# A change to a kernel

A Trainium2 kernel in raw Bass. Each change is traced through the code before it is run; then its result is given, and at the end why.

## The inputs

The reference program's inputs, by name, type and shape:

~~~text
L0_attn_x: float32 [8, 512, 128]
L0_attn_wq: float32 [128, 128]
L0_attn_wk: float32 [128, 128]
L0_attn_wv: float32 [128, 128]
L0_attn_wo: float32 [128, 128]
L0_attn_w1: float32 [128, 352]
L0_attn_w2: float32 [352, 128]
L0_attn_w3: float32 [128, 352]
L0_attn_ln1_g: float32 [128]
L0_attn_ln1_b: float32 [128]
L0_attn_ln2_g: float32 [128]
L0_attn_ln2_b: float32 [128]
L0_ffn_theta: float32 [128, 128]
L0_ffn_phi: float32 [128, 128]
L0_ffn_theta_noise: float32 [128, 128]
L0_ffn_phi_noise: float32 [128, 128]
~~~

## The kernel

This version passes the check below. Parts that the changes do not touch are left out, as marked.

~~~python
import math
import concourse.bass as bass
import concourse.mybir as mybir
import numpy as np
from contextlib import ExitStack
FP32 = mybir.dt.float32
BF16 = mybir.dt.bfloat16
ALU = mybir.AluOpType
ACT = mybir.ActivationFunctionType
AX = mybir.AxisListType.X
BATCH, SEQ, DIM = 8, 512, 128
HEADS = 16
HD = DIM // HEADS
HIDDEN = 352
P = 128
TILES = SEQ // P
PAIRS = HEADS // 2
QUADS = HEADS // 4
CHUNKS = [(0, 128), (128, 128), (256, 96)]
# ... lines 20 to 26 left out
SPLIT_ROWS = 16 * len(SLOTS_Q)
SHIFT_ROWS = SPLIT_ROWS + 1
K_DMAS, Q_DMAS = 16 * 3, 16 * 12
A_USES = 7
# ... lines 31 to 34 left out
def build(nc, x, cos_t, sin_t, wq, wk, wv, wo, w1, w2, w3, g1, b1, g2, b2,
          theta, phi, theta_n, phi_n, out):
    ctx = ExitStack()
    with ctx:
        def sb(name, shape, dt=FP32):
            return ctx.enter_context(nc.sbuf_tensor(name, shape, dt))
        def sem(name):
            return ctx.enter_context(nc.semaphore(name))
# ... lines 43 to 46 left out
        cos_sb = sb("cos_sb", [P, SEQ])
        sin_sb = sb("sin_sb", [P, SEQ])
        wqk = sb("wqk", [P, 4, P])
        wv_sb = sb("wv_sb", [P, P])
        wo_sb = sb("wo_sb", [P, P])
        w1_sb = sb("w1_sb", [P, HIDDEN])
        w3_sb = sb("w3_sb", [P, HIDDEN])
        w2_sb = sb("w2_sb", [P, 3, P])
        gb = sb("gb", [P, 4])
        raw = sb("raw", [P, 4, P])
        ang = sb("ang", [P, 2, P])
        turns = sb("turns", [P, 2, P])
# ... lines 59 to 75 left out
        n1T = sb("n1T", [P, SEQ])
        rot = sb("rot", [P, 2, 2, SEQ])
# ... lines 78 to 80 left out
        vaug = sb("vaug", [P, 2, TILES, HEADS, 32])
        qz = sb("qz", [P, 2, PAIRS, 2, SEQ], BF16)
        ks = sb("ks", [P, 2, PAIRS, SEQ], BF16)
# ... lines 84 to 98 left out
        n2T = sb("n2T", [P, SEQ])
        up = sb("up", [P, 3, SEQ])
        sg = sb("sg", [P, 5, SEQ])
        act_up = sb("act_up", [P, 3, SEQ])
        gated = sb("gated", [P, 3, SEQ])
        x2 = sb("x2", [P, TILES, P])
        n3 = sb("n3", [P, TILES, P])
        n3T = sb("n3T", [P, SEQ])
        t_sq = sb("t_sq", [P, TILES, 2 * P])
        t_z = sb("t_z", [P, TILES, P])
        x3 = sb("x3", [P, TILES, P])
        s_ps = ctx.enter_context(nc.psum_tensor("s_ps", [P, 3, 512], FP32))
        a_ps = ctx.enter_context(nc.psum_tensor("a_ps", [P, 2, 512], FP32))
# ... lines 112 to 120 stand in the diff
        spec_ready = sem("spec_ready")
        rot_ready = sem("rot_ready")
        x_in = sem("x_in")
        x_stats = sem("x_stats")
        x_mv = sem("x_mv")
        x_negm = sem("x_negm")
        x_lnvar = sem("x_lnvar")
        x_rstd = sem("x_rstd")
# ... lines 129 to 131 left out
        front_mm = sem("front_mm")
        front_dve = sem("front_dve")
# ... lines 134 to 174 left out
        tail_mm = sem("tail_mm")
        tail_dve = sem("tail_dve")
# ... lines 177 to 187 left out
        silu_u = sem("silu_u")
# ... lines 189 to 192 left out
        x2_rstd = sem("x2_rstd")
        n3_ready = sem("n3_ready")
        z2_ready = sem("z2_ready")
        lnz2 = sem("lnz2")
        mag2 = sem("mag2")
        x3_ready = sem("x3_ready")
        stored = sem("stored")
# ... lines 200 to 207 stand in the diff
            eng.sem_inc(waits_passed, 1)
        def batches(eng, first, body, tail):
            def peeled(b):
                body(b, b % 2, b + 2 <= last, b + 1 <= last, b >= 1, b >= 2)
            first()
            peeled(0)
            peeled(1)
            with eng.Fori(1, BATCH // 2 - 1) as pair:
                body(2 * pair, 0, True, True, True, True)
                body(2 * pair + 1, 1, True, True, True, True)
            peeled(last - 1)
            peeled(last)
# ... lines 220 to 234 stand in the diff
                    wait_alone(sp, x1_ready, f - 1)
                if not (isinstance(f, int) and f < 1):
                    wait_alone(sp, x_in, 16 * f)
                sp.dma_start(xt[:, p, :, :], x[f].rearrange("(t p) d -> p t d", p=P)).then_inc(x_in, 16)
            def stack(f, p):
                if not (isinstance(f, int) and f < 1):
                    wait_alone(sp, q_stacked, Q_DMAS * f)
                    wait_alone(sp, k_stacked, K_DMAS * f)
                def spill_q(part, s, n):
                    sp.wait_ge(s, n)
                    sp.dma_start(q_dram[part], parts[:, 0, part, :]).then_inc(q_spilled, 16)
                def spill_k(part, s, n):
                    sp.wait_ge(s, n)
                    sp.dma_start(k_dram[:, part], parts[:, 1, part, :]).then_inc(k_spilled, 16)
                def stack_q(part):
                    wait_alone(sp, q_spilled, 48 * f + 16 * (part + 1))
                    if part == 0 and not (isinstance(f, int) and f < 2):
                        sp.wait_ge(pv_done, 16 * (f - 1))
                    src = q_dram[part].rearrange("(s g d) n -> g d s n", g=2, d=HD)
                    for j in range(len(SLOTS_Q)):
                        for g in range(2) if SLOTS_Q[j] == part else ():
                            sp.dma_start(qz[16 * j + 8 * g:16 * j + 8 * g + 8, p, :, g, :], src[g]).then_inc(q_stacked, 16)
# ... lines 257 to 265 left out
                sp.wait_ge(k_spilled, 48 * (f + 1))
                for row, n in ((0, 3), (48, 2), (80, 1)):
                    sp.dma_start(ks[row:row + 16 * n, p, :, :],
                                 k_dram[:, 0:n].rearrange("s a r n -> (a r) s n")).then_inc(k_stacked, 16)
            def store(w):
                wait_alone(sp, x3_ready, w + 1)
                sp.dma_start(out[w].rearrange("(t p) d -> p t d", p=P), x3[:, :, :]).then_inc(stored, 16)
            def step(f, p):
                if not (isinstance(f, int) and f == last):
                    load_x(f + 1, 1 - p)
                stack(f, p)
# ... lines 277 to 282 stand in the diff
                step(2 * pair + 1, 1)
                step(2 * pair + 2, 0)
            step(last, 1)
            for w in range(BATCH - 3, BATCH):
                store(w)
            sp.wait_ge(stored, 16 * BATCH + 16)
        @block.gpsimd
        def _(pool):
# ... lines 291 to 298 stand in the diff
            nc.gpsimd.affine_select(out=causal_mask[:], in_=causal_mask[:], compare_op=ALU.is_ge, fill=NEG, base=0,
                                    pattern=[[0, 4], [-1, P]], channel_multiplier=1).then_inc(masks_made, 1)
            nc.gpsimd.affine_select(out=band_mask[:], in_=band_mask[:], compare_op=ALU.is_ge, fill=NEG, base=0,
                                    pattern=[[0, 2], [1, 2 * P]], channel_multiplier=-1).then_inc(consts_made, 1)
# ... lines 303 to 308 stand in the diff
                                                  ALU.add, ALU.mult)
                ins.then_inc(done, 1)
            def f_n0(f, p):
                pool.wait_ge(x_rstd, f + 1)
                wait_alone(pool, x_negm, f + 1)
                norm(n0, xt[:, p], f_negm[:, 0], f_rs[:, 0], n0_ready)
            def f_yn(f):
# ... lines 316 to 318 left out
            def f_y(f, p):
                norm(y[:, p], x1, f_negm[:, 1], f_rs[:, 1], y_ready)
                pool.wait_ge(y_ready, f + 1)
                nc.gpsimd.tensor_tensor(xy[:, p, :, :], x1[:, :, :], y[:, p, :, :], ALU.add).then_inc(xy_ready, 1)
            def f_rope(f, i):
                pool.wait_ge(front_dve, 6 * f + 3 + 2 * i)
                nc.gpsimd.tensor_tensor(roped[:, i, :], rot[:, i, 0, :], rot[:, i, 1, :], ALU.add).then_inc(roped_ready, 1)
            def f_resid_q(f):
                pool.wait_ge(high_ready, 2 * f + 1)
                nc.gpsimd.tensor_tensor(resid[:, 0, :], roped[:, 0, :], parts[:, 0, 0, :], ALU.subtract).then_inc(resid_q, 1)
            def f_low_q(f):
                pool.wait_ge(mid_ready, 2 * f + 1)
                pool.wait_ge(resid_q, f + 1)
                nc.gpsimd.tensor_tensor(parts[:, 0, 2, :], resid[:, 0, :], parts[:, 0, 1, :], ALU.subtract).then_inc(low_q, 1)
            def mask(b, s):
# ... lines 334 to 336 left out
                ins = nc.gpsimd.affine_select(out=own, in_=own, compare_op=ALU.is_ge, fill=0.0, base=0,
                                              pattern=[[0, 4], [1, P]], channel_multiplier=-1)
                if kt < 3:
                    nxt = prob[:, s % 4, :, :, P:2 * P].rearrange("p a g n -> p (a g) n")
                    ins = nc.gpsimd.affine_select(out=nxt, in_=nxt, compare_op=ALU.is_ge, fill=0.0, base=0,
                                                  pattern=[[0, 4], [-1, P]], channel_multiplier=1)
                ins.then_inc(masked, 1)
# ... lines 344 to 347 left out
            def t_u(w, c):
                pool.wait_ge(silu_s, 3 * w + c + 1)
                r = CHUNKS[c][1]
                nc.gpsimd.tensor_tensor(act_up[0:r, c, :], up[0:r, c, :], sg[0:r, 2 + c, :], ALU.mult).then_inc(silu_u, 1)
            def t_n3(w):
                pool.wait_ge(x2_rstd, w + 1)
                wait_alone(pool, x2_negm, w + 1)
# ... lines 355 to 360 stand in the diff
                f_resid_q(0)
                f_rope(0, 1)
                f_low_q(0)
                f_n0(1, 1)
            def body(b, p, has_early, has_front, has_tail, has_late):
                f, w = b + 1, b - 1
                for h in range(UNITS):
# ... lines 368 to 392 left out
            def tail():
                t_n3(last - 1)
                t_n2(last)
                for c in range(3):
                    t_u(last, c)
                t_n3(last)
            batches(pool, first, body, tail)
        @block.scalar
        def _(act):
            act.wait_ge(angles, 6)
            nc.scalar.activation(spec_w[:, 0:P], ang[:, 0, :], ACT.Sin).then_inc(spec_ready, 1)
            nc.scalar.activation(spec_w[:, P:2 * P], ang[:, 1, :], ACT.Sin).then_inc(spec_ready, 1)
            act.preload_act_table_set("natural_log_exp_and_others")
            def rsqrt(dst, tmp, var, lnsem, done, n):
                nc.scalar.activation(tmp, var, ACT.Ln, bias=eps_ap[:, 0:1]).then_inc(lnsem, 1)
                act.wait_ge(lnsem, n)
                nc.scalar.activation(dst, tmp, ACT.Exp, scale=-0.5).then_inc(done, 1)
            def magnitude(dst, tmp, z, lnsem, done, n):
                nc.scalar.activation(tmp, z, ACT.Ln, bias=eps_ap[:, 1:2]).then_inc(lnsem, 1)
                act.wait_ge(lnsem, n)
                nc.scalar.activation(dst, tmp, ACT.Exp, scale=0.5, bias=eps_ap[:, 2:3]).then_inc(done, 1)
# ... lines 414 to 416 left out
            def f_n0T(f):
                act.wait_ge(early_mm, 3 * f + 1)
                nc.scalar.activation(n0T[:, :], f_ps[:, :], ACT.Copy).then_inc(early_act, 1)
            def f_square(f, half):
                act.wait_ge(early_mm, 3 * f + 2 + half)
                nc.scalar.activation(f_sq[:, 2 * half:2 * half + 2, :].rearrange("p t n -> p (t n)"), f_ps[:, :],
# ... lines 423 to 426 left out
            def f_rs1(f):
                act.wait_ge(x1_mv, f + 1)
                rsqrt(f_rs[:, 1, :], f_ln[:, 1, :], f_mv[:, 1, :, 1], x1_lnvar, x1_rstd, f + 1)
            def f_rs2(f):
                act.wait_ge(vy_ready, f + 1)
                rsqrt(f_rs[:, 2, :], f_ln[:, 2, :], f_vyt[:, 1, :], vy_ln, vy_rstd, f + 1)
# ... lines 433 to 440 left out
            def maxT(a, c):
# ... lines 442 to 444 left out
                nc.scalar.activation(mxT[:, c % 2, :], a_ps[0:16, 1, 0:P], ACT.Copy, scale=-1.0).then_inc(maxT_out, 1)
            def shift(a, p, c):
                act.wait_ge(maxT_out, 4 * a + c + 1)
                dst = qz[SPLIT_ROWS:SHIFT_ROWS, p, 2 * c:2 * c + 2, :, :].rearrange("o s g n -> o (s g n)")
                act.dma_start(dst, mxT[:, c % 2, :]).then_inc(shift_in, 16)
            def exp(b, v):
# ... lines 451 to 455 left out
                bank = s_ps[:, v % 3, 0:2 * n].rearrange("p (g n) -> p g n", g=2)
                nc.scalar.activation(prob[:, (v // 2) % 4, v % 2, :, 0:n], bank, ACT.Exp, scale=SCALE).then_inc(exp_done, 1)
# ... lines 458 to 463 left out
            def t_sig(w, c):
                r = CHUNKS[c][1]
                act.wait_ge(tail_dve, 10 * w + 4 + c)
                nc.scalar.activation(sg[0:r, 0, :], up[0:r, c, :], ACT.Exp, scale=-1.0).then_inc(silu_e, 1)
# ... lines 468 to 474 left out
            def t_n3T(w):
                act.wait_ge(late_mm, 3 * w + 1)
                nc.scalar.activation(n3T[:, :], t_ps[:, :], ACT.Copy).then_inc(late_act, 1)
            def t_square(w, half):
                act.wait_ge(late_mm, 3 * w + 2 + half)
                nc.scalar.activation(t_sq[:, 2 * half:2 * half + 2, :].rearrange("p t n -> p (t n)"), t_ps[:, :],
                                     ACT.Square).then_inc(late_act, 1)
            def t_mag2(w):
                act.wait_ge(z2_ready, w + 1)
                magnitude(t_z[:, :, :], t_z[:, :, :], t_z[:, :, :], lnz2, mag2, w + 1)
            def first():
                for f in range(2):
                    f_rs0(f)
                    f_n0T(f)
# ... lines 489 to 503 stand in the diff
                    exp(b, h)
                    if h == 2 and has_tail:
                        o_copy(w, 3)
                    if h in (10, 18, 26):
                        o_copy(b, h // 8 - 1)
                    if h < 24 and h % 8 == MAXT_AT:
                        maxT(b, h // 8 + 1)
# ... lines 511 to 538 left out
                    if has_early:
# ... lines 540 to 547 left out
                        if h == 30:
                            f_rs1(b + 2)
                        if h == 31:
                            f_rs2(b + 2)
            def tail():
                o_copy(last, 3)
                t_n3T(last - 1)
                t_square(last - 1, 0)
                t_square(last - 1, 1)
                t_rs0(last)
                t_mag2(last - 1)
                for c in range(3):
                    t_sig(last, c)
                t_rs1(last)
                t_n3T(last)
                t_square(last, 0)
                t_square(last, 1)
                t_mag2(last)
# ... lines 566 to 599 stand in the diff
                ins.then_inc(s_st, 1)
                wait_alone(dve, s_st, n)
                for t in range(TILES):
                    ins = nc.vector.bn_aggr(mv[:, t, :], st[:, t, :])
                ins.then_inc(s_mv, 1)
                dve.wait_ge(s_mv, n)
                nc.vector.tensor_scalar(negm, mv[:, :, 0], -1.0, None, ALU.mult).then_inc(s_neg, 1)
            def f_stats0(f, p):
                dve.wait_ge(x_in, 16 * (f + 1))
                stats(xt[:, p], f_st[:, 0], f_mv[:, 0], f_negm[:, 0, :], x_stats, x_mv, x_negm, f + 1)
            def f_z1(f):
                dve.wait_ge(early_act, 3 * f + 3)
                nc.vector.tensor_tensor(f_z[:, :, :], f_sq[:, :, 0:P], f_sq[:, :, P:2 * P], ALU.add).then_inc(z1_ready, 1)
            def f_x1(f, p):
# ... lines 614 to 616 left out
                nc.vector.tensor_tensor(x1[:, :, :], xt[:, p, :, :], f_z[:, :, :], ALU.add).then_inc(x1_ready, 1)
                dve.wait_ge(x1_ready, f + 1)
                stats(x1, f_st[:, 1], f_mv[:, 1], f_negm[:, 1, :], x1_stats, x1_mv, x1_negm, f + 1)
            def f_vy(f):
                dve.wait_ge(x1_rstd, f + 1)
                nc.vector.tensor_tensor(f_vyt[:, 0, :], f_mv[:, 1, :, 1], f_rs[:, 1, :], ALU.mult).then_inc(vy_part, 1)
                dve.wait_ge(vy_part, f + 1)
                nc.vector.tensor_tensor(f_vyt[:, 1, :], f_vyt[:, 0, :], f_rs[:, 1, :], ALU.mult).then_inc(vy_ready, 1)
            def f_rs2(f):
                dve.wait_ge(vy_rstd, f + 1)
                nc.vector.tensor_tensor(f_rs[:, 3, :], f_rs[:, 1, :], f_rs[:, 2, :], ALU.mult).then_inc(rs2_ready, 1)
# ... lines 628 to 636 stand in the diff
                    dve.wait_ge(pv_done, 16 * (f - 1))
                nc.vector.tensor_copy(vaug[:, p, :, :, 0:HD].rearrange("p t h d -> p (t h) d"),
                                      f_ps[:, :].rearrange("p (a d) -> p a d", d=HD)).then_inc(front_dve, 1)
            def f_resid_k(f):
                dve.wait_ge(high_ready, 2 * f + 2)
                nc.vector.tensor_tensor(resid[:, 1, :], roped[:, 1, :], parts[:, 1, 0, :], ALU.subtract).then_inc(resid_k, 1)
            def f_low_k(f):
                dve.wait_ge(mid_ready, 2 * f + 2)
                nc.vector.tensor_tensor(parts[:, 1, 2, :], resid[:, 1, :], parts[:, 1, 1, :], ALU.subtract).then_inc(low_k, 1)
            def amax(a, c, j):
                dve.wait_ge(max_scores, A_USES * (4 * a + c) + j + 1)
                bank = a_ps[:, j % 2, :]
                if j == 0:
                    dst = mx[:, c % 2, :, :, 0]
                    src = bank.rearrange("p (s g n) -> p s g n", s=2, g=2)
                else:
                    t, pr = (j + 1) // 2, (j + 1) % 2
                    dst, src = mx[:, c % 2, pr, :, t], bank.rearrange("p (g n) -> p g n", g=2)
                nc.vector.tensor_reduce(dst, src, AX, ALU.max).then_inc(max_done, 1)
            def o_norm(b, c):
# ... lines 657 to 660 left out
                if c == 0 and not (isinstance(b, int) and b < 1):
                    dve.wait_ge(tail_mm, 10 * (b - 1) + 1)
                for t in range(TILES):
                    dst = attn[:, t, 32 * c:32 * c + 32].rearrange("p (h d) -> p h d", h=4)
                    ins = nc.vector.tensor_tensor(dst, oT[:, t, :, 0:HD],
                                                  rden[:, t, :].unsqueeze(2).to_broadcast([P, 4, HD]), ALU.mult)
                ins.then_inc(attn_done, 1)
            def t_attnT(w):
                dve.wait_ge(tail_mm, 10 * w + 1)
                nc.vector.tensor_copy(attnT[:, :], t_ps[:, :]).then_inc(tail_dve, 1)
            def t_h(w, p):
                wait_alone(dve, xy_ready, w + 1)
                dve.wait_ge(tail_mm, 10 * w + 2)
                nc.vector.tensor_tensor(h[:, :, :], t_ps[:, :].rearrange("p (t n) -> p t n", t=TILES),
                                        y[:, p, :, :], ALU.add)
                nc.vector.tensor_tensor(hx1[:, :, :], t_ps[:, :].rearrange("p (t n) -> p t n", t=TILES),
                                        xy[:, p, :, :], ALU.add).then_inc(tail_dve, 1)
                dve.wait_ge(tail_dve, 10 * w + 2)
                stats(h, t_st[:, 0], t_mv[:, 0], t_negm[:, 0, :], h_stats, h_mv, h_negm, w + 1)
# ... lines 680 to 694 stand in the diff
                    dve.wait_ge(x3_ready, w)
                nc.vector.tensor_tensor(x2[:, :, :], t_ps[:, :].rearrange("p (t n) -> p t n", t=TILES),
                                        hx1[:, :, :], ALU.add).then_inc(tail_dve, 1)
                dve.wait_ge(tail_dve, 10 * w + 10)
                stats(x2, t_st[:, 1], t_mv[:, 1], t_negm[:, 1, :], x2_stats, x2_mv, x2_negm, w + 1)
            def t_z2(w):
                dve.wait_ge(late_act, 3 * w + 3)
                nc.vector.tensor_tensor(t_z[:, :, :], t_sq[:, :, 0:P], t_sq[:, :, P:2 * P], ALU.add).then_inc(z2_ready, 1)
            def t_x3(w):
                dve.wait_ge(mag2, w + 1)
                dve.wait_ge(stored, 16 * w + 16)
# ... lines 706 to 728 stand in the diff
                    c, k = divmod(h, 8)
                    if c < 3 or has_front:
                        for j in (MAX_AT if c < 3 else MAX_AT_NEXT)[k]:
                            amax(*((b, c + 1) if c < 3 else (f, 0)), j)
                    if h == 3 and has_tail:
                        o_norm(w, 3)
                    if h in (11, 19, 27):
                        o_norm(b, h // 8 - 1)
                    if has_tail:
# ... lines 738 to 743 left out
                        if h in (11, 12, 13):
                            t_up(w, h - 11)
                        if h in (14, 16, 18):
                            t_gate(w, (h - 14) // 2)
# ... lines 748 to 754 left out
                    if has_front:
                        if h == 3:
                            f_n1T(f)
                        if h in (7, 8, 9, 10):
                            f_rot(f, (h - 7) // 2, (h - 7) % 2)
# ... lines 760 to 765 left out
                    if has_early:
# ... lines 767 to 772 left out
                        if h == 31:
                            f_vy(b + 2)
                            f_rs2(b + 2)
            def tail():
                o_norm(last, 3)
                t_attnT(last)
                t_h(last, last % 2)
                t_z2(last - 1)
# ... lines 781 to 789 stand in the diff
            batches(dve, first, body, tail)
# ... lines 791 to 801 stand in the diff
                ins.then_inc(done, 1)
            def spectral(dst, srcT, half, done):
                for i in range(2):
                    t = 2 * half + i
                    ins = mm(dst[:, i * 2 * P:(i + 1) * 2 * P], srcT[:, t * P:(t + 1) * P], spec_w[:, :],
                             start=True, stop=True)
                ins.then_inc(done, 1)
            def f_T0(f):
                pe.wait_ge(n0_ready, f + 1)
                if not (isinstance(f, int) and f < 1):
                    pe.wait_ge(front_dve, 6 * f)
                transposes(f_ps, n0, early_mm)
            def f_spec(f, half):
                pe.wait_ge(early_act, 3 * f + 1 + half)
                spectral(f_ps, n0T, half, early_mm)
            def f_T1(f):
# ... lines 818 to 826 stand in the diff
                    ins = mm(f_ps[:, t * P:(t + 1) * P], n1T[:, t * P:(t + 1) * P], wv_sb[:, :], start=True, stop=True)
                ins.then_inc(front_mm, 1)
            def amax(a, p, c, j):
                quad = 4 * a + c
                if c == 0 and j == 0:
                    pe.wait_ge(k_stacked, K_DMAS * (a + 1))
                    pe.wait_ge(q_stacked, Q_DMAS * (a + 1))
                first_ever = isinstance(a, int) and a == 0 and c == 0
                if j >= 2 or (j == 0 and not first_ever):
                    pe.wait_ge(max_done, A_USES * quad + max(j - 1, 0))
                if j == 1 and not first_ever:
                    pe.wait_ge(maxT_out, quad)
                bank = a_ps[:, j % 2, :]
                if j == 0:
                    mm(bank, ident_b[:, :], causal_mask[:].rearrange("p h n -> p (h n)"), start=True, stop=True)
                    for hh in range(4):
                        pr, g = 2 * c + hh // 2, hh % 2
                        ins = mm(bank[:, hh * P:(hh + 1) * P], qz[0:SPLIT_ROWS, p, pr, g, 0:P],
                                 ks[0:SPLIT_ROWS, p, pr, 0:P], start=False, stop=True, skip_group_check=True)
                else:
                    t, pr = (j + 1) // 2, 2 * c + (j + 1) % 2
                    mm(bank, ident_b[:, :], band_mask[:].rearrange("p h n -> p (h n)"), start=True, stop=True)
                    for g in range(2):
                        ins = mm(bank[:, g * 2 * P:(g + 1) * 2 * P], qz[0:SPLIT_ROWS, p, pr, g, t * P:(t + 1) * P],
                                 ks[0:SPLIT_ROWS, p, pr, (t - 1) * P:(t + 1) * P], start=False, stop=True,
                                 skip_group_check=True)
                ins.then_inc(max_scores, 1)
            def maxT(a, c):
                pe.wait_ge(max_done, A_USES * (4 * a + c + 1))
                nc.tensor.transpose(a_ps[0:16, 1, 0:P], mx[:, c % 2, :, :, :].rearrange("p s g t -> p (s g t)"),
                                    ident[:, :]).then_inc(maxT_mm, 1)
            def score(b, p, v):
# ... lines 859 to 864 left out
                mm(s_ps[:, v % 3, 0:2 * n], ks[0:SHIFT_ROWS, p, pr, kt * P:(kt + 1) * P],
                   qz[0:SHIFT_ROWS, p, pr, :, kt * P:kt * P + n], start=True, stop=True).then_inc(scores, 1)
            def pv(b, p, s):
# ... lines 868 to 872 left out
                for hh in range(4):
                    ins = mm(o_ps[32 * hh:32 * hh + 32, kt * P:kt * P + n], vaug[:, p, kt, 4 * c + hh, :],
                             prob[:, s % 4, hh // 2, hh % 2, 0:n], start=(kt == 0), stop=(kt == 3),
                             skip_group_check=True)
                ins.then_inc(pv_done, 1)
            def oT(b, c):
                pe.wait_ge(o_out, 4 * b + c + 1)
                for t in range(TILES):
                    ins = nc.tensor.transpose(o_ps[:, t * P:(t + 1) * P], o_sb[:, t * P:(t + 1) * P], ident[:, :])
                ins.then_inc(oT_mm, 1)
            def t_attn(w):
                pe.wait_ge(attn_done, 4 * w + 4)
                if not (isinstance(w, int) and w < 1):
                    pe.wait_ge(tail_dve, 10 * w)
                transposes(t_ps, attn, tail_mm)
            def t_wo(w):
                pe.wait_ge(tail_dve, 10 * w + 1)
                for t in range(TILES):
                    ins = mm(t_ps[:, t * P:(t + 1) * P], attnT[:, t * P:(t + 1) * P], wo_sb[:, :], start=True, stop=True)
                ins.then_inc(tail_mm, 1)
            def t_n2(w):
                pe.wait_ge(n2_ready, w + 1)
                if isinstance(w, int) and w < 1:
                    pe.wait_ge(tail_dve, 2)
# ... lines 897 to 914 stand in the diff
                if isinstance(w, int) and w == last:
                    pe.wait_ge(tail_dve, 10 * w + 10)
                else:
                    pe.wait_ge(tail_dve, 10 * w + 12)
                transposes(t_ps, n3, late_mm)
            def t_spec(w, half):
                pe.wait_ge(late_act, 3 * w + 1 + half)
                spectral(t_ps, n3T, half, late_mm)
# ... lines 923 to 938 stand in the diff
                    c, k = divmod(h, 8)
                    uses = MAX_AT[k] if c < 3 else MAX_AT_NEXT[k] if has_front else ()
                    a = (b, p, c + 1) if c < 3 else (f, 1 - p, 0)
                    score(b, p, h)
                    if h == 1 and has_tail:
                        pv(w, 1 - p, 15)
                    if k == MAXT_AT and c < 3 or k == MAXT_AT_NEXT and c == 3 and has_front:
                        maxT(a[0], a[2])
                    for j in uses[0:1]:
                        amax(*a, j)
                    if h == 3 and has_tail:
                        oT(w, 3)
                    if h in (11, 19, 27):
                        oT(b, h // 8 - 1)
                    if has_tail:
                        if h == 10:
                            t_n2(w)
                        if h in (11, 12, 13):
# ... lines 957 to 964 stand in the diff
                        if h in (8, 9):
                            t_spec(b - 2, h - 8)
                    for j in uses[1:]:
                        amax(*a, j)
                    if has_tail:
                        if h == 4:
                            t_attn(w)
                        if h == 5:
                            t_wo(w)
                    if has_front:
                        if h == 3:
                            f_T1(f)
                        if h in (7, 8, 9, 10):
                            f_proj(f, h - 7)
# ... lines 979 to 991 left out
            def tail():
                w, p = last, last % 2
                pv(w, p, 15)
                oT(w, 3)
                t_attn(w)
                t_wo(w)
                t_n3(w - 1)
                t_spec(w - 1, 0)
# ... lines 1000 to 1008 stand in the diff
            batches(pe, first, body, tail)
_INS = ['L0_attn_x', 'L0_attn_wq', 'L0_attn_wk', 'L0_attn_wv', 'L0_attn_wo', 'L0_attn_w1', 'L0_attn_w2', 'L0_attn_w3',
        'L0_attn_ln1_g', 'L0_attn_ln1_b', 'L0_attn_ln2_g', 'L0_attn_ln2_b', 'L0_ffn_theta', 'L0_ffn_phi',
        'L0_ffn_theta_noise', 'L0_ffn_phi_noise']
def rope_tables():
    freqs = (1.0 / np.float32(THETA) ** (np.arange(0, HD, 2, dtype=np.float32) / np.float32(HD))).astype(np.float32)
    angle = np.outer(freqs, np.arange(SEQ, dtype=np.float32)).astype(np.float32)
    rows = np.tile(np.repeat(angle, 2, axis=0), (HEADS, 1))
    return np.cos(rows).astype(np.float32), np.sin(rows).astype(np.float32)
def kernel(**inputs):
# ... lines 1019 to 1025 left out
    for name in _INS:
        a = np.ascontiguousarray(inputs[name])
        give(name, a.reshape(DIM, 1) if a.ndim == 1 else a)
    cos_t, sin_t = rope_tables()
    give("cos_table", cos_t)
    give("sin_table", sin_t)
    out = nc.dram_tensor("out", (BATCH, SEQ, DIM), FP32, kind="ExternalOutput").ap()
    a = {n.replace("L0_attn_", "").replace("L0_ffn_", ""): v for n, v in aps.items()}
    build(nc, a["x"], a["cos_table"], a["sin_table"], a["wq"], a["wk"], a["wv"], a["wo"], a["w1"], a["w2"], a["w3"],
          a["ln1_g"], a["ln1_b"], a["ln2_g"], a["ln2_b"], a["theta"], a["phi"], a["theta_noise"], a["phi_noise"], out)
    r = run(nc, [arrays], core_ids=[0])
    return r.results[0]["out"]
~~~

## The check

Each version is built for the chip and then run in the instruction-level simulator with its race detector on. The run must end, and the outputs must be finite and agree with the reference within bounds. A version can fail by a data race, a semaphore race, a deadlock, NaN or inf, wrong values, a read of memory that it has not written, or a refusal by the build. The simulator fills memory that was never written with NaN and refuses most reads of bytes that still belong to an earlier tile. The race detector takes semaphore waits and drains, with what follows from them, as order. Queue order serves between TensorE's matmuls and transposes, except in the row-tile case below; on another engine it does not order a compute instruction's write after an earlier compute instruction's read, whatever the distance. It also counts as data races, when nothing orders them, two engines on one PSUM bank and 32-partition quadrant, reads included; two matmuls from different row tiles of one tiling mode into one bank and quadrant; and two Pool instructions in which different Q7 cores both read or both write the same 16 partitions, the cores being counted from each operand's start partition. A wait on an engine's compute instruction covers its earlier compute instructions. Most reads of SBUF or PSUM bytes last written under another tensor's name are refused, padding included.

## Change 1, to the kernel above

~~~diff
--- before.py
+++ after.py
@@ -112,9 +112,13 @@
         o_ps = ctx.enter_context(nc.psum_tensor("o_ps", [P, 512], FP32))
         f_ps = ctx.enter_context(nc.psum_tensor("f_ps", [P, 512], FP32))
         t_ps = ctx.enter_context(nc.psum_tensor("t_ps", [P, 512], FP32))
-        weights_in = sem("weights_in")
+        angles_in = sem("angles_in")
+        qk_in = sem("qk_in")
+        front_in = sem("front_in")
+        tail_in = sem("tail_in")
         consts_made = sem("consts_made")
         masks_made = sem("masks_made")
+        ones_made = sem("ones_made")
         consts_dve = sem("consts_dve")
         angles = sem("angles")
         angle_step = sem("angle_step")
@@ -200,8 +204,9 @@
         waits_passed = sem("waits_passed")
         q_dram = nc.dram_tensor("q_dram", (3, P, SEQ), BF16).ap()
         k_dram = nc.dram_tensor("k_dram", (PAIRS, 3, 16, SEQ), BF16).ap()
+        FIRST_BANKS = (f_ps[:, :], s_ps[:, 0, :], s_ps[:, 1, :], s_ps[:, 2, :])
+        LAST_BANKS = (s_ps[:, 0, :], s_ps[:, 1, :], s_ps[:, 2, :], a_ps[:, 0, :], a_ps[:, 1, :], f_ps[:, :])
         block = ctx.enter_context(nc.Block())
-        N_WEIGHTS = 18
         last = BATCH - 1
         def wait_alone(eng, s, n):
             eng.wait_ge(s, n)
@@ -220,15 +225,17 @@
             tail()
         @block.sync
         def _(sp):
-            for dst, src in (
-                (raw[:, 0, :], theta), (raw[:, 1, :], theta_n), (raw[:, 2, :], phi), (raw[:, 3, :], phi_n),
-                (wqk[:, 0, :], wq), (wqk[:, 2, :], wk), (wv_sb[:, :], wv), (cos_sb[:, :], cos_t),
-                (sin_sb[:, :], sin_t), (wo_sb[:, :], wo), (w1_sb[:, :], w1), (w3_sb[:, :], w3),
-                (w2_sb[:, 0:2, :], w2[0:256, :].rearrange("(c p) d -> p c d", p=P)),
-                (w2_sb[0:96, 2, :], w2[256:352, :]),
-                (gb[:, 0:1], g1), (gb[:, 1:2], b1), (gb[:, 2:3], g2), (gb[:, 3:4], b2),
-            ):
-                sp.dma_start(dst, src).then_inc(weights_in, 16)
+            loads = (
+                (angles_in, raw[:, 0, :], theta), (angles_in, raw[:, 1, :], theta_n),
+                (angles_in, raw[:, 2, :], phi), (angles_in, raw[:, 3, :], phi_n),
+                (qk_in, wqk[:, 0, :], wq), (qk_in, wqk[:, 2, :], wk),
+                (front_in, gb[:, 0:1], g1), (front_in, gb[:, 1:2], b1),
+                (front_in, gb[:, 2:3], g2), (front_in, gb[:, 3:4], b2),
+                (front_in, cos_sb[:, :], cos_t), (front_in, sin_sb[:, :], sin_t), (front_in, wv_sb[:, :], wv),
+                (tail_in, wo_sb[:, :], wo), (tail_in, w1_sb[:, :], w1), (tail_in, w3_sb[:, :], w3),
+                (tail_in, w2_sb[:, 0:2, :], w2[0:256, :].rearrange("(c p) d -> p c d", p=P)),
+                (tail_in, w2_sb[0:96, 2, :], w2[256:352, :]),
+            )
             sp.sem_inc(stored, 16)
             def load_x(f, p):
                 if not (isinstance(f, int) and f < 2):
@@ -277,6 +284,10 @@
                 if not (isinstance(f, int) and f < 3):
                     store(f - 3)
             load_x(0, 0)
+            for done, dst, src in loads:
+                sp.dma_start(dst, src).then_inc(done, 16)
+            wait_alone(sp, consts_dve, 5)
+            wait_alone(sp, ones_made, 2)
             for f in range(3):
                 step(f, f % 2)
             with sp.Fori(1, BATCH // 2 - 1) as pair:
@@ -291,8 +302,6 @@
             for n, (t, v) in enumerate(((ident, 0.0), (ident_b, 0.0), (band_mask, 0.0), (causal_mask, 0.0))):
                 nc.gpsimd.memset(t[:], v).then_inc(consts_made, 1)
             pool.wait_ge(consts_made, 4)
-            nc.gpsimd.memset(ks[96:128, :, :, :], 1.0).then_inc(masks_made, 1)
-            pool.wait_ge(masks_made, 1)
             for t in (ident, ident_b):
                 nc.gpsimd.affine_select(out=t[:, :], in_=t[:, :], compare_op=ALU.not_equal, fill=1.0, base=0,
                                         pattern=[[-1, P]], channel_multiplier=1).then_inc(masks_made, 1)
@@ -303,6 +312,9 @@
             pool.wait_ge(consts_made, 5)
             nc.gpsimd.affine_select(out=band_mask[:], in_=band_mask[:], compare_op=ALU.is_ge, fill=NEG, base=P,
                                     pattern=[[0, 2], [-1, 2 * P]], channel_multiplier=1).then_inc(masks_made, 1)
+            def ones():
+                nc.gpsimd.memset(ks[:], 1.0).then_inc(ones_made, 1)
+                nc.gpsimd.memset(vaug[:], 1.0).then_inc(ones_made, 1)
             def norm(dst, src, negm, rs, done):
                 for t in range(TILES):
                     ins = nc.gpsimd.tensor_scalar(dst[:, t, :], src[:, t, :], negm[:, t:t + 1], rs[:, t:t + 1],
@@ -355,6 +367,7 @@
                 norm(n3, x2, t_negm[:, 1], t_rs[:, 1], n3_ready)
             def first():
                 f_n0(0, 0)
+                ones()
                 f_yn(0)
                 f_y(0, 0)
                 f_rope(0, 0)
@@ -489,15 +502,17 @@
                     f_square(f, 0)
                     f_square(f, 1)
                     f_mag1(f)
-                    f_rs1(f)
-                    f_rs2(f)
                     if f == 0:
+                        f_rs1(0)
+                        f_rs2(0)
                         f_high(0, 0)
                         f_mid(0, 0)
                         f_high(0, 1)
                         f_mid(0, 1)
                 maxT(0, 0)
                 shift(0, 0, 0)
+                f_rs1(1)
+                f_rs2(1)
             def body(b, p, has_early, has_front, has_tail, has_late):
                 f, w = b + 1, b - 1
                 for h in range(UNITS):
@@ -566,34 +581,35 @@
             batches(act, first, body, tail)
         @block.vector
         def _(dve):
-            nc.vector.memset(qz[:], 0.0).then_inc(consts_dve, 1)
-            nc.vector.memset(vaug[:], 1.0).then_inc(consts_dve, 1)
             for i, v in enumerate((EPS, TINY, math.log(0.5), 1.0)):
                 nc.vector.memset(eps_ap[:, i:i + 1], v).then_inc(consts_dve, 1)
-            dve.wait_ge(weights_in, 16 * N_WEIGHTS)
-            nc.vector.tensor_tensor(ang[:, 0, :], raw[:, 0, :], raw[:, 1, :], ALU.add).then_inc(angles, 1)
-            nc.vector.tensor_tensor(ang[:, 1, :], raw[:, 2, :], raw[:, 3, :], ALU.add).then_inc(angles, 1)
-            dve.wait_ge(angles, 2)
-            nc.vector.tensor_scalar(ang[:, 0, :], ang[:, 0, :], math.pi / 2, None, ALU.add).then_inc(angle_step, 1)
-            dve.wait_ge(angle_step, 1)
-            big = 1.5 * 2 ** 23
-            nc.vector.tensor_scalar(turns[:], ang[:], 1 / (2 * math.pi), big, ALU.mult, ALU.add).then_inc(angle_step, 1)
-            dve.wait_ge(angle_step, 2)
-            nc.vector.tensor_scalar(turns[:], turns[:], big, None, ALU.subtract).then_inc(angle_step, 1)
-            dve.wait_ge(angle_step, 3)
-            nc.vector.scalar_tensor_tensor(out=ang[:], in0=turns[:], scalar=-6.28125, in1=ang[:],
-                                           op0=ALU.mult, op1=ALU.add).then_inc(angle_step, 1)
-            dve.wait_ge(angle_step, 4)
-            nc.vector.scalar_tensor_tensor(out=ang[:], in0=turns[:], scalar=-(2 * math.pi - 6.28125), in1=ang[:],
-                                           op0=ALU.mult, op1=ALU.add).then_inc(angle_step, 1)
-            dve.wait_ge(angle_step, 5)
-            nc.vector.tensor_scalar(ang[:], ang[:], float(np.float32(3.1415925)), -float(np.float32(3.1415925)),
-                                    ALU.min, ALU.max).then_inc(angles, 4)
-            for i in (0, 2):
-                src = wqk[:, i, :].rearrange("p (j e) -> p j e", e=2)
-                dst = wqk[:, i + 1, :].rearrange("p (j e) -> p j e", e=2)
-                nc.vector.tensor_scalar(dst[:, :, 0], src[:, :, 1], -1.0, None, ALU.mult).then_inc(rot_ready, 1)
-                nc.vector.tensor_copy(dst[:, :, 1], src[:, :, 0]).then_inc(rot_ready, 1)
+            def setup_weights():
+                dve.wait_ge(angles_in, 16 * 4)
+                nc.vector.tensor_tensor(ang[:, 0, :], raw[:, 0, :], raw[:, 1, :], ALU.add).then_inc(angles, 1)
+                nc.vector.tensor_tensor(ang[:, 1, :], raw[:, 2, :], raw[:, 3, :], ALU.add).then_inc(angles, 1)
+                dve.wait_ge(angles, 2)
+                nc.vector.tensor_scalar(ang[:, 0, :], ang[:, 0, :], math.pi / 2, None, ALU.add).then_inc(angle_step, 1)
+                dve.wait_ge(angle_step, 1)
+                big = 1.5 * 2 ** 23
+                nc.vector.tensor_scalar(turns[:], ang[:], 1 / (2 * math.pi), big, ALU.mult, ALU.add).then_inc(angle_step, 1)
+                dve.wait_ge(angle_step, 2)
+                nc.vector.tensor_scalar(turns[:], turns[:], big, None, ALU.subtract).then_inc(angle_step, 1)
+                dve.wait_ge(angle_step, 3)
+                nc.vector.scalar_tensor_tensor(out=ang[:], in0=turns[:], scalar=-6.28125, in1=ang[:],
+                                               op0=ALU.mult, op1=ALU.add).then_inc(angle_step, 1)
+                dve.wait_ge(angle_step, 4)
+                nc.vector.scalar_tensor_tensor(out=ang[:], in0=turns[:], scalar=-(2 * math.pi - 6.28125), in1=ang[:],
+                                               op0=ALU.mult, op1=ALU.add).then_inc(angle_step, 1)
+                dve.wait_ge(angle_step, 5)
+                nc.vector.tensor_scalar(ang[:], ang[:], float(np.float32(3.1415925)), -float(np.float32(3.1415925)),
+                                        ALU.min, ALU.max).then_inc(angles, 4)
+                dve.wait_ge(qk_in, 16 * 2)
+                for i in (0, 2):
+                    src = wqk[:, i, :].rearrange("p (j e) -> p j e", e=2)
+                    dst = wqk[:, i + 1, :].rearrange("p (j e) -> p j e", e=2)
+                    nc.vector.tensor_scalar(dst[:, :, 0], src[:, :, 1], -1.0, None, ALU.mult).then_inc(rot_ready, 1)
+                    nc.vector.tensor_copy(dst[:, :, 1], src[:, :, 0]).then_inc(rot_ready, 1)
+                nc.vector.memset(qz[:], 0.0).then_inc(consts_dve, 1)
             def stats(src, st, mv, negm, s_st, s_mv, s_neg, n):
                 for t in range(TILES):
                     ins = nc.vector.bn_stats(st[:, t, :], src[:, t, :])
@@ -628,9 +644,9 @@
             def f_n1T(f):
                 dve.wait_ge(front_mm, 6 * f + 1)
                 nc.vector.tensor_scalar(n1T[:, :], f_ps[:, :], gb[:, 0:1], gb[:, 1:2], ALU.mult, ALU.add).then_inc(front_dve, 1)
-            def f_rot(f, i, j):
+            def f_rot(f, i, j, bank=None):
                 dve.wait_ge(front_mm, 6 * f + 2 + 2 * i + j)
-                nc.vector.tensor_tensor(rot[:, i, j, :], f_ps[:, :], (sin_sb if j else cos_sb)[:, :], ALU.mult).then_inc(front_dve, 1)
+                nc.vector.tensor_tensor(rot[:, i, j, :], f_ps[:, :] if bank is None else bank, (sin_sb if j else cos_sb)[:, :], ALU.mult).then_inc(front_dve, 1)
             def f_v(f, p):
                 dve.wait_ge(front_mm, 6 * f + 6)
                 if not (isinstance(f, int) and f < 2):
@@ -680,15 +696,15 @@
             def t_n2T(w):
                 dve.wait_ge(tail_mm, 10 * w + 3)
                 nc.vector.tensor_scalar(n2T[:, :], t_ps[:, :], gb[:, 2:3], gb[:, 3:4], ALU.mult, ALU.add).then_inc(tail_dve, 1)
-            def t_up(w, c):
+            def t_up(w, c, bank=None):
                 r = CHUNKS[c][1]
                 dve.wait_ge(tail_mm, 10 * w + 4 + c)
-                nc.vector.tensor_scalar(up[0:r, c, :], t_ps[0:r, :], -43.0, None, ALU.max).then_inc(tail_dve, 1)
-            def t_gate(w, c):
+                nc.vector.tensor_scalar(up[0:r, c, :], (t_ps if bank is None else bank)[0:r, :], -43.0, None, ALU.max).then_inc(tail_dve, 1)
+            def t_gate(w, c, bank=None):
                 r = CHUNKS[c][1]
                 dve.wait_ge(tail_mm, 10 * w + 7 + c)
                 dve.wait_ge(silu_u, 3 * w + c + 1)
-                nc.vector.tensor_tensor(gated[0:r, c, :], t_ps[0:r, :], act_up[0:r, c, :], ALU.mult).then_inc(tail_dve, 1)
+                nc.vector.tensor_tensor(gated[0:r, c, :], (t_ps if bank is None else bank)[0:r, :], act_up[0:r, c, :], ALU.mult).then_inc(tail_dve, 1)
             def t_x2(w):
                 dve.wait_ge(tail_mm, 10 * w + 10)
                 if not (isinstance(w, int) and w < 1):
@@ -706,23 +722,26 @@
                 nc.vector.tensor_tensor(x3[:, :, :], x2[:, :, :], t_z[:, :, :], ALU.add).then_inc(x3_ready, 1)
             def first():
                 f_stats0(0, 0)
+                setup_weights()
                 f_z1(0)
                 f_x1(0, 0)
                 f_vy(0)
                 f_rs2(0)
+                dve.wait_ge(front_in, 16 * 7)
                 f_n1T(0)
                 for i in range(4):
-                    f_rot(0, i // 2, i % 2)
+                    f_rot(0, i // 2, i % 2, FIRST_BANKS[i])
+                dve.wait_ge(ones_made, 2)
                 f_v(0, 0)
                 f_resid_k(0)
                 f_low_k(0)
                 f_stats0(1, 1)
                 f_z1(1)
+                for j in range(A_USES):
+                    amax(0, 0, j)
                 f_x1(1, 1)
                 f_vy(1)
                 f_rs2(1)
-                for j in range(A_USES):
-                    amax(0, 0, j)
             def body(b, p, has_early, has_front, has_tail, has_late):
                 f, w = b + 1, b - 1
                 for h in range(UNITS):
@@ -781,9 +800,9 @@
                 t_n2T(last)
                 t_x3(last - 1)
                 for c in range(3):
-                    t_up(last, c)
+                    t_up(last, c, LAST_BANKS[c])
                 for c in range(3):
-                    t_gate(last, c)
+                    t_gate(last, c, LAST_BANKS[3 + c])
                 t_x2(last)
                 t_z2(last)
                 t_x3(last)
@@ -791,11 +810,7 @@
         @block.tensor
         def _(pe):
             mm = nc.tensor.matmul
-            pe.wait_ge(masks_made, 5)
-            pe.wait_ge(consts_dve, 6)
-            pe.wait_ge(weights_in, 16 * N_WEIGHTS)
-            pe.wait_ge(rot_ready, 4)
-            pe.wait_ge(spec_ready, 2)
+            pe.wait_ge(masks_made, 4)
             def transposes(dst, src, done):
                 for t in range(TILES):
                     ins = nc.tensor.transpose(dst[:, t * P:(t + 1) * P], src[:, t, :], ident[:, :])
@@ -818,9 +833,9 @@
                 pe.wait_ge(yn_ready, f + 1)
                 pe.wait_ge(early_act, 3 * f + 3)
                 transposes(f_ps, yn, front_mm)
-            def f_proj(f, i):
-                pe.wait_ge(front_dve, 6 * f + 1 + i)
-                mm(f_ps[:, :], wqk[:, i, :], n1T[:, :], start=True, stop=True).then_inc(front_mm, 1)
+            def f_proj(f, i, bank=None):
+                pe.wait_ge(front_dve, 6 * f + 1 + (i if bank is None else 0))
+                mm(f_ps[:, :] if bank is None else bank, wqk[:, i, :], n1T[:, :], start=True, stop=True).then_inc(front_mm, 1)
             def f_v(f):
                 pe.wait_ge(front_dve, 6 * f + 5)
                 for t in range(TILES):
@@ -897,18 +912,17 @@
                 else:
                     pe.wait_ge(late_act, 3 * w)
                 transposes(t_ps, n2, tail_mm)
-            def t_ffn(w, i):
+            def t_ffn(w, i, bank=None):
                 at, r = CHUNKS[i % 3]
-                pe.wait_ge(tail_dve, 10 * w + 3 + i)
-                mm(t_ps[0:r, :], (w3_sb if i >= 3 else w1_sb)[:, at:at + r], n2T[:, :], start=True, stop=True).then_inc(tail_mm, 1)
-            def t_w2(w, half):
-                if half == 0:
-                    pe.wait_ge(tail_dve, 10 * w + 9)
-                for t in (2 * half, 2 * half + 1):
-                    for c, (_, r) in enumerate(CHUNKS):
-                        ins = mm(t_ps[:, t * P:(t + 1) * P], gated[0:r, c, t * P:(t + 1) * P], w2_sb[0:r, c, :],
-                                 start=(c == 0), stop=(c == 2))
-                if half == 1:
+                pe.wait_ge(tail_dve, 10 * w + 3 + (i if bank is None else 0))
+                mm((t_ps if bank is None else bank)[0:r, :], (w3_sb if i >= 3 else w1_sb)[:, at:at + r], n2T[:, :], start=True, stop=True).then_inc(tail_mm, 1)
+            def t_w2(w, c, gates=9):
+                pe.wait_ge(tail_dve, 10 * w + gates)
+                r = CHUNKS[c][1]
+                for t in range(TILES):
+                    ins = mm(t_ps[:, t * P:(t + 1) * P], gated[0:r, c, t * P:(t + 1) * P], w2_sb[0:r, c, :],
+                             start=(c == 0 and t == 0), stop=(c == 2), skip_group_check=True)
+                if c == 2:
                     ins.then_inc(tail_mm, 1)
             def t_n3(w):
                 pe.wait_ge(n3_ready, w + 1)
@@ -923,16 +937,21 @@
             def first():
                 for f in range(2):
                     f_T0(f)
+                    if f == 0:
+                        pe.wait_ge(spec_ready, 2)
                     f_spec(f, 0)
                     f_spec(f, 1)
                     if f == 0:
                         f_T1(0)
+                        pe.wait_ge(rot_ready, 4)
                         for i in range(4):
-                            f_proj(0, i)
+                            f_proj(0, i, FIRST_BANKS[i])
                         f_v(0)
                 for j in range(A_USES):
                     amax(0, 0, 0, j)
                 maxT(0, 0)
+                pe.wait_ge(ones_made, 2)
+                pe.wait_ge(tail_in, 16 * 5)
             def body(b, p, has_early, has_front, has_tail, has_late):
                 f, w = b + 1, b - 1
                 for h in range(UNITS):
@@ -957,8 +976,11 @@
                             t_ffn(w, h - 11)
                         if h in (14, 16, 18):
                             t_ffn(w, 3 + (h - 14) // 2)
-                        if h in (19, 20):
-                            t_w2(w, h - 19)
+                        if h == 19:
+                            t_w2(w, 0)
+                            t_w2(w, 1)
+                        if h == 20:
+                            t_w2(w, 2)
                     if has_late:
                         if h == 7:
                             t_n3(b - 2)
@@ -1000,9 +1022,9 @@
                 t_spec(w - 1, 1)
                 t_n2(w)
                 for i in range(6):
-                    t_ffn(w, i)
-                t_w2(w, 0)
-                t_w2(w, 1)
+                    t_ffn(w, i, LAST_BANKS[i])
+                for c in range(3):
+                    t_w2(w, c, 7 + c)
                 t_n3(w)
                 t_spec(w, 0)
                 t_spec(w, 1)
~~~

### Trace

1. The diff, hunk by hunk.
 - Semaphores: `weights_in` is split into `angles_in`, `qk_in`, `front_in`, `tail_in`. `ones_made` is new.
 - Bank tuples: `FIRST_BANKS` is `f_ps` and `s_ps` 0-2. `LAST_BANKS` is `s_ps` 0-2, `a_ps` 0-1 and `f_ps`.
 - SP: x(0) loads first, then 18 loads, then waits on `consts_dve` 5 and `ones_made` 2.
 - Pool: the `ks[96:128]` memset and its wait go. `ones()` fills all of `ks` and `vaug` after `f_n0(0,0)`.
 - ACT: `f_rs1(1)` and `f_rs2(1)` move behind `maxT` and `shift`.
 - DVE: weight setup moves behind `f_stats0(0,0)`, the `qz` memset to its end, and the `vaug` memset goes. There are new waits, the seven `amax` calls precede `f_x1(1,1)`, and banks become arguments.
 - PE: opening waits shrink to `masks_made` 4 and spread out. `f_proj` and `t_ffn` take banks, and `t_w2` loops by chunk with one `start`.

2. Load counts. `angles_in` has raw ×4, and DVE waits 16*4. `qk_in` has 2, and DVE waits 16*2. `front_in` has gb ×4, cos, sin, wv = 7, waited at 16*7. `tail_in` has wo, w1, w3 and two w2 pieces = 5, waited at 16*5. The sum is 18, as before. Each wait takes the full total, so no partial DMA completion can meet it.

3. Does each consumer sit behind its load? `wqk` on PE: `pe.wait_ge(rot_ready, 4)` follows DVE's `qk_in` wait. `wv_sb` on PE: `f_v(0)` waits `front_dve` 5, whose DVE instructions stand after the `front_in` wait. `gb`, cos and sin are read by DVE after the same wait. `wo`, `w1`, `w3` and `w2` are first read in a body with a tail, behind `tail_in` at the end of PE's `first`. `spec_w` has `spec_ready` 2 before `f_spec(0,0)`.

4. Mask counts. `masks_made` now gets two identity selects, the causal select and the final band select: 4, and PE waits 4. The removed Pool wait at 1 ordered only the `ks` memset; the selects still follow `consts_made` 4.

5. `consts_dve` counts four `eps_ap` memsets plus `qz` = 5, and SP waits 5. ACT reads `eps_ap` without waiting on it, but `act.wait_ge(angles, 6)` needs DVE instructions later than those memsets, and such a wait covers the earlier ones.

6. Could the full `ks` memset overwrite stacked rows? SP passes `wait_alone(sp, ones_made, 2)` before `step(0, 0)`, so every `ks` DMA comes later. The DMAs cover rows 0-47, 48-79 and 80-95. Row 96, `SHIFT_ROWS - 1`, keeps 1.0. PE reads after `k_stacked`, and before scores it also waits `ones_made` 2. The `qz` DMAs and PE reads follow `consts_dve` 5 through SP. The ACT shift into `qz` follows `maxT_out`, which descends from PE's `q_stacked` wait. Ordered.

7. `vaug`: DVE waits `ones_made` 2 before `f_v(0,0)`, so columns 0:HD are written over the ones. The remaining columns are Pool's, and PE has its own wait before `pv`. Both Pool memsets span all 128 partitions from 0, so each core keeps its own 16 partitions.

8. Is there a start-up cycle? SP waits Pool's `ones`. Pool waits `x_rstd` 1 and `x_negm` 1. ACT gives `x_rstd` after `angles` 6, which DVE gives after `f_stats0(0,0)` and the angle loads. SP issued x(0) and all loads before its waits. `consts_dve` 5 depends only on the first six loads and x(0). No edge returns to SP's wait.

9. Moved DVE `amax`. DVE now does `f_stats0(1)`, `f_z1(1)`, seven `amax`, `f_x1(1)`. PE's `amax` needs the stacked q and k, which need front 0 only. PE reaches it after `f_T0(1)` and `f_spec(1)`, which need Pool `f_n0(1,1)` and ACT `n0T`. Both are available before `f_x1(1)`. ACT's `maxT(0,0)` needs PE `maxT`, which needs `max_done` 7, before `f_x1(1)` on DVE. ACT's `f_rs1(1)` then meets `x1_mv` 2. Had ACT kept `f_rs1(1)` in the loop, `maxT` would merely have waited behind it; no circle either way. `f_mag1(1)` stays before `maxT`, so `f_x1(1)` has its magnitude.

10. Reuse across that move. `f_ln` slot 1 is rewritten by ACT after `x1_mv` 2, issued by DVE after it waited `x1_rstd` 1, so the old Exp has read it. `f_vyt` slot 0 follows DVE's own `vy_ready` 1 wait. Part of `f_x1` (614-616) is left out; its relative order to Pool's reads is unchanged.

11. `FIRST_BANKS`. PE waits `front_dve` 1 for all four projections. i=0 writes `f_ps` after `f_n1T` read it; i=1..3 write untouched `s_ps` banks. DVE's `f_rot` waits `front_mm` 2, 3, 4, 5 and reads the matching bank. `f_v(0)` waits `front_dve` 5, so `f_ps` is free, and later scores into `s_ps` follow that wait on PE. Pool's `f_rope` thresholds 3 and 5 still match. Each DVE multiply has one PSUM input.

12. `LAST_BANKS`, w = 7: are other engines still in those banks? ACT's last exp reads of `s_ps` and its copy from `a_ps` bank 1 precede `o_copy(last, 3)`. PE's `oT(w, 3)` waits `o_out` 32, which covers them. DVE's last reads of `a_ps` and `f_ps` precede `o_norm(last, 3)`, and `t_attn` waits `attn_done` 32. ACT's `f_ps` reads are earlier than that `o_copy`. All six banks are idle.

13. Tail counts. `n2T` makes `tail_dve` 73; all six `t_ffn` wait 73 and raise `tail_mm` 74..79. `t_up` waits 74, 75, 76 and `t_gate` 77, 78, 79. Ups make `tail_dve` 74-76, gates 77-79. `t_w2(w, c, 7 + c)` waits 77, 78, 79, exactly its own chunk. `t_ps` was last read by `n2T` at 73, and ACT's reads were closed by `late_act` 21 in `t_n2`. `up` rewritten early? Pool and ACT reads for w=6 preceded `silu_u`, which DVE's earlier gates waited for. No issue.

14. One `start` in `t_w2`. PSUM bits: as the Trainium skill's PSUM page states, a `first_mm` matmul clears the bits of the entire 2 KiB bank over the quadrants written. The output has M=128, so c=0, t=0 clears all four quadrants. t=1..3 at c=0 find clear bits and overwrite; c=1 and c=2 add. t=0 is not cleared again. The old loop restarted per t after finishing each; the new interleaving would break if each t had `start`, and it has not. Per-element order stays c 0, 1, 2. K is 128, 128, 96, all from row 0, so no separate row tiles arise.

15. In a middle body, h=19 runs c=0, 1 after `tail_dve` 10w+9, and h=20 runs c=2 and raises `tail_mm` 10w+10. Printed work between writes `s_ps` and `a_ps`; late work on `t_ps` is at h 7-9. Lines 979-991 are left out, but the old halves also straddled h 19-20. `t_x2` reads only after c=2.

16. Operands: slicing `bank[0:r, :]` on a [P, 512] view is one bank, partition 0 start; 512 fp32 fits. Net semaphores grow by four and no SBUF is added.

17. Weighing: every removed opening wait has a printed replacement, and the start-up graph has no cycle. The riskiest new access is the shared-bank accumulation of `t_w2`, closed by `start=(c == 0 and t == 0)`. Next is the last batch's use of `a_ps` and `s_ps`, closed by the `o_out` and `attn_done` waits. The forecast is a pass, with the residual risk in left-out lines.

Verdict before the run: it passes the check (chance of passing: 89 in 100).

### Result

The version passed the check.

## Why change 1 passed

A near version failed with a data race:

~~~text
PsumBankConflict: PSUM bank conflict (core 0): DVE READ(t_ps) and the earlier PE WRITE(t_ps) both use PSUM bank 7, partitions 0-31, and nothing orders them: the earlier instruction is PE instruction #447 and engine DVE is only synchronized with PE instructions through #427.
Prior Instruction I-4871 :  PE Matmult out=[dt.float32@t_ps_set+384:[[512, 128], [1, 128]]] in=[dt.float32@w2_sb_set+128:[[384, 128], [1, 128]], dt.float32@gated_set+896:[[1536, 128], [1, 128]]] start_tensor_calc=False stop_tensor_calc=False tile_size=(128, 128) tile_position=(0, 0) 
[cut]
~~~

From that version to this one:

~~~diff
--- before.py
+++ after.py
@@ -917,6 +917,6 @@
                 pe.wait_ge(tail_dve, 10 * w + 3 + (i if bank is None else 0))
                 mm((t_ps if bank is None else bank)[0:r, :], (w3_sb if i >= 3 else w1_sb)[:, at:at + r], n2T[:, :], start=True, stop=True).then_inc(tail_mm, 1)
-            def t_w2(w, c):
-                pe.wait_ge(tail_dve, 10 * w + 7 + c)
+            def t_w2(w, c, gates=9):
+                pe.wait_ge(tail_dve, 10 * w + gates)
                 r = CHUNKS[c][1]
                 for t in range(TILES):
@@ -1025,5 +1025,5 @@
                     t_ffn(w, i, LAST_BANKS[i])
                 for c in range(3):
-                    t_w2(w, c)
+                    t_w2(w, c, 7 + c)
                 t_n3(w)
                 t_spec(w, 0)
~~~

The easiest place to break is the body's `t_w2`. There every gate product and every `t_w2` sum share the one bank `t_ps`. `t_w2(w, 0)` and `t_w2(w, 1)` run at h == 19, just after the last `t_ffn`, whose result `t_gate(w, 2)` still has to read. The default `gates=9` makes them wait for `tail_dve` 10w+9, which is that third gate's increment, so all three gate reads have finished. The passing kernel before had the same threshold under `half == 0`.

The near version waited for 10w+7+c everywhere: 10w+7 and 10w+8 for c = 0 and 1. That covers `gated`, but not the bank. Its message shows a PE write to `t_ps` at +384 from `w2_sb` at +128 and `gated` at +896 (512 + 384), so c = 1, t = 3. The DVE read is likely `t_gate(w, 2)`, synchronized with PE only through #427, not #447.

In the tail, `7 + c` is enough. The gates read `LAST_BANKS[3 + c]`, never `t_ps`, whose last reader `t_n2T` is already covered by 10w+3. The deciding rule is in the message and on the PSUM page: two engines on one bank and quadrant need an order.

On a chip. No chip run of this version is shown, and a pass in the simulator leaves that open.

The trace in hindsight. The forecast was right. Step 15 holds the deciding number, `tail_dve` 10w+9 at h == 19, but does not tie it to `t_gate(w, 2)` reading `t_ps`. Step 13 shows why 77, 78, 79 are enough in the tail.

Step 10 is false: "follows DVE's own vy_ready 1 wait". ACT waits on `vy_ready`; DVE waits on `vy_rstd` 1 in `f_rs2(0)`, and that closes both `f_vyt` slots.

Step 14 holds for the `has_written` bits. The near version had the same single `start` and still raced, through its wait. Step 17 names only `start` as the closing line for `t_w2`, where `gates=9` was also needed.

Steps 10 and 15 rest partly on left-out lines. The pass settles their doubts for the checker only.

To carry over. When a matmul's wait is loosened to the chunk that it reads, check also that every other engine has finished reading the PSUM bank that it writes. Check each caller apart, since banks given as arguments can make one wait safe in the tail and a race in the body.
